# Reordering the Vector engine's opening work in the gating block: split reciprocal of the denominators, phase 0 run ahead of the loop, and a new share of bias additions for GpSimd

A Trainium2 kernel in raw Bass, reviewed for correctness before it was run.

## The reference

~~~python
import numpy as np
import jax
import jax.numpy as jnp
def _softmax(x, axis=-1):
    return jax.nn.softmax(x, axis=axis)
def _gelu(x):
    return jax.nn.gelu(x, approximate=True)
def _silu(x):
    return jax.nn.silu(x)
def _sigmoid(x):
    return jax.nn.sigmoid(x)
def _layernorm(x, axis=-1, eps=1e-05):
    m = jnp.mean(x, axis=axis, keepdims=True)
    v = jnp.var(x, axis=axis, keepdims=True)
    return (x - m) / jnp.sqrt(v + eps)
def _scatter_add(tgt, idx, src, axis=0):
    return tgt.at[idx].add(src)
def _segment_sum(src, seg, n):
    return jax.ops.segment_sum(src, seg, n)
kernel_name = 'mk_gps_d1_gnn_r8_3eda02'
def setup_inputs(seed: int=0):
    np.random.seed(seed)
    _w = jnp.asarray
    def _rec_inputs():
        import jax
        import jax.numpy as jnp
        _gk = jax.random.key(seed)
        x = -0.0003713 + 1 * jax.random.normal(jax.random.fold_in(_gk, 1), (6250, 256), jnp.float32)
        src = jax.random.randint(jax.random.fold_in(_gk, 2), (200000,), 0, 6250, jnp.int32)
        dst = jax.random.randint(jax.random.fold_in(_gk, 3), (200000,), 0, 6250, jnp.int32)
        _o = jnp.argsort(dst, stable=True)
        src = src[_o]
        dst = dst[_o]
        return (x, src, dst)
    x, src, dst = _rec_inputs()
    def _L0_gnn_setup():
        import jax, jax.numpy as jnp
        import numpy as np
        N = 6250
        E = 100000
        H = 8
        C = 32
        HS = H * C
        NEG_SLOPE = 0.2
        EPS = 1e-16
        key = jax.random.key(seed)
        ks = jax.random.split(key, 6)
        x = jax.random.normal(ks[0], (N, HS), dtype=jnp.float32)
        edge_index = jax.random.randint(ks[1], (2, E), 0, N, dtype=jnp.int64)
        W = jax.random.normal(ks[2], (HS, HS), dtype=jnp.float32) * (1.0 / np.sqrt(HS))
        att_src = jax.random.normal(ks[3], (H, C), dtype=jnp.float32) * (1.0 / np.sqrt(C))
        att_dst = jax.random.normal(ks[4], (H, C), dtype=jnp.float32) * (1.0 / np.sqrt(C))
        bias = jax.random.normal(ks[5], (HS,), dtype=jnp.float32) * 0.02
        return {'x': x, 'edge_index': edge_index, 'W': W, 'att_src': att_src, 'att_dst': att_dst, 'bias': bias}
    _L0_gnn_all = _L0_gnn_setup()
    _L0_gnn_in = {k: v for k, v in _L0_gnn_all.items() if k in ('W', 'att_src', 'att_dst', 'bias')}
    del _L0_gnn_all
    def _L0_mix_setup():
        import jax, jax.numpy as jnp
        import numpy as np
        A, Bc, Cc = (0.5, 1.0, 1.0)
        H = 8
        EPS = 1e-12
        def _normalize(t):
            n = jnp.linalg.norm(t, axis=-1, keepdims=True)
            return t / jnp.maximum(n, EPS)
        key = jax.random.key(seed)
        ks = jax.random.split(key, 5)
        B, N, C = (8, 256, 256)
        D = C // H
        x = jax.random.normal(ks[0], (B, N, C), dtype=jnp.float32)
        Wqkv = jax.random.normal(ks[1], (3 * H * D, C), dtype=jnp.float32) * 0.02
        bqkv = jnp.zeros((3 * H * D,), dtype=jnp.float32)
        Wproj = jax.random.normal(ks[2], (C, H * D), dtype=jnp.float32) * 0.02
        bproj = jnp.zeros((C,), dtype=jnp.float32)
        temperature = jnp.ones((1, H, 1, 1), dtype=jnp.float32)
        return {'x': x, 'Wqkv': Wqkv, 'bqkv': bqkv, 'Wproj': Wproj, 'bproj': bproj, 'temperature': temperature}
    _L0_mix_all = _L0_mix_setup()
    _L0_mix_in = {k: v for k, v in _L0_mix_all.items() if k in ('Wqkv', 'bqkv', 'Wproj', 'bproj', 'temperature')}
    del _L0_mix_all
    def _L0_ffn_setup():
        import jax, jax.numpy as jnp
        import numpy as np
        B, S, H, F, E, K = (8, 512, 256, 512, 16, 2)
        EPS = 1e-05
        key = jax.random.key(seed)
        ks = jax.random.split(key, 9)
        sc = 0.02
        return {'x': jax.random.normal(ks[0], (B, S, H), dtype=jnp.float32), 'gate_w': jax.random.normal(ks[1], (H, E), dtype=jnp.float32) * sc, 'gate_b': jnp.zeros((E,), dtype=jnp.float32), 'w1': jax.random.normal(ks[2], (E, H, F), dtype=jnp.float32) * sc, 'b1': jnp.zeros((E, F), dtype=jnp.float32), 'w2': jax.random.normal(ks[3], (E, F, H), dtype=jnp.float32) * sc, 'b2': jnp.zeros((E, H), dtype=jnp.float32), 'gamma': jnp.ones((H,), dtype=jnp.float32), 'beta': jnp.zeros((H,), dtype=jnp.float32)}
    _L0_ffn_all = _L0_ffn_setup()
    _L0_ffn_in = {k: v for k, v in _L0_ffn_all.items() if k in ('gate_w', 'gate_b', 'w1', 'b1', 'w2', 'b2', 'gamma', 'beta')}
    del _L0_ffn_all
    return {'x': x, 'src': src, 'dst': dst, 'L0_gnn_W': _L0_gnn_in['W'], 'L0_gnn_att_src': _L0_gnn_in['att_src'], 'L0_gnn_att_dst': _L0_gnn_in['att_dst'], 'L0_gnn_bias': _L0_gnn_in['bias'], 'L0_mix_Wqkv': _L0_mix_in['Wqkv'], 'L0_mix_bqkv': _L0_mix_in['bqkv'], 'L0_mix_Wproj': _L0_mix_in['Wproj'], 'L0_mix_bproj': _L0_mix_in['bproj'], 'L0_mix_temperature': _L0_mix_in['temperature'], 'L0_ffn_gate_w': _L0_ffn_in['gate_w'], 'L0_ffn_gate_b': _L0_ffn_in['gate_b'], 'L0_ffn_w1': _L0_ffn_in['w1'], 'L0_ffn_b1': _L0_ffn_in['b1'], 'L0_ffn_w2': _L0_ffn_in['w2'], 'L0_ffn_b2': _L0_ffn_in['b2'], 'L0_ffn_gamma': _L0_ffn_in['gamma'], 'L0_ffn_beta': _L0_ffn_in['beta']}
def reference(x, src, dst, L0_gnn_W, L0_gnn_att_src, L0_gnn_att_dst, L0_gnn_bias, L0_mix_Wqkv, L0_mix_bqkv, L0_mix_Wproj, L0_mix_bproj, L0_mix_temperature, L0_ffn_gate_w, L0_ffn_gate_b, L0_ffn_w1, L0_ffn_b1, L0_ffn_w2, L0_ffn_b2, L0_ffn_gamma, L0_ffn_beta):
    import jax
    import jax.numpy as jnp
    def _L0_gnn_ref(x, edge_index, W, att_src, att_dst, bias):
        import jax, jax.numpy as jnp
        import numpy as np
        N = 6250
        E = 100000
        H = 8
        C = 32
        HS = H * C
        NEG_SLOPE = 0.2
        EPS = 1e-16
        src, dst = (edge_index[0], edge_index[1])
        xw = (x @ W).reshape(N, H, C)
        a_src = jnp.einsum('nhc,hc->nh', xw, att_src)
        a_dst = jnp.einsum('nhc,hc->nh', xw, att_dst)
        e = a_src[src] + a_dst[dst]
        e = jax.nn.leaky_relu(e, NEG_SLOPE)
        m = jax.ops.segment_max(e, dst, num_segments=N)
        m = jnp.where(jnp.isfinite(m), m, 0.0)
        ex = jnp.exp(e - m[dst])
        denom = jax.ops.segment_sum(ex, dst, num_segments=N)
        alpha = ex / (denom[dst] + EPS)
        msg = xw[src] * alpha[:, :, None]
        out = jax.ops.segment_sum(msg, dst, num_segments=N)
        out = out.reshape(N, HS) + bias
        return jax.nn.relu(out)
    def _L0_mix_ref(x, Wqkv, bqkv, Wproj, bproj, temperature):
        import jax, jax.numpy as jnp
        import numpy as np
        A, Bc, Cc = (0.5, 1.0, 1.0)
        H = 8
        EPS = 1e-12
        def _normalize(t):
            n = jnp.linalg.norm(t, axis=-1, keepdims=True)
            return t / jnp.maximum(n, EPS)
        B, N, C = x.shape
        D = C // H
        scale = float(D) ** 0.25
        qkv = (x @ Wqkv.T + bqkv).reshape(B, N, 3, H, D)
        qkv = jnp.transpose(qkv, (2, 0, 3, 1, 4))
        q, k, v = (qkv[0], qkv[1], qkv[2])
        q = q * scale
        v1 = jnp.concatenate([jnp.ones((B, H, N, 1), dtype=v.dtype), v], axis=-1)
        qn = _normalize(q) * (scale * temperature)
        kn = _normalize(k) * scale
        vN = v1 / N
        kv_mod = jnp.einsum('bhni,bhnj,bhne->bhije', kn, kn, vN)
        kv = jnp.einsum('bhnd,bhne->bhde', kn, vN)
        vsum = jnp.sum(vN, axis=-2)[:, :, None, :]
        y = A * jnp.einsum('bhni,bhnj,bhije->bhne', qn, qn, kv_mod) + scale ** 2 * Bc * jnp.einsum('bhnd,bhde->bhne', qn, kv) + scale ** 4 * Cc * vsum
        y_norm, y = (y[..., :1], y[..., 1:])
        y = y / y_norm
        out = jnp.transpose(y, (0, 2, 1, 3)).reshape(B, N, H * D)
        return out @ Wproj.T + bproj
    def _L0_ffn_ref(x, gate_w, gate_b, w1, b1, w2, b2, gamma, beta):
        import jax, jax.numpy as jnp
        import numpy as np
        B, S, H, F, E, K = (8, 512, 256, 512, 16, 2)
        EPS = 1e-05
        gate_logits = x @ gate_w + gate_b
        topk_vals, topk_idx = jax.lax.top_k(gate_logits, K)
        topk_w = jax.nn.softmax(topk_vals, axis=-1)
        h = jax.nn.relu(jnp.einsum('bsh,ehf->bsef', x, w1) + b1)
        expert_out = jnp.einsum('bsef,efh->bseh', h, w2) + b2
        sel = jnp.take_along_axis(expert_out, topk_idx[:, :, :, None], axis=2)
        moe = jnp.sum(topk_w[..., None] * sel, axis=2)
        y = x + moe
        mu = jnp.mean(y, axis=-1, keepdims=True)
        var = jnp.var(y, axis=-1, keepdims=True)
        return (y - mu) / jnp.sqrt(var + EPS) * gamma + beta
    edge_index = jnp.stack([src, dst])
    xn = _layernorm(x, axis=-1)
    x = x + _L0_gnn_ref(xn, edge_index, L0_gnn_W, L0_gnn_att_src, L0_gnn_att_dst, L0_gnn_bias) + _L0_mix_ref(xn[None], L0_mix_Wqkv, L0_mix_bqkv, L0_mix_Wproj, L0_mix_bproj, L0_mix_temperature)[0]
    x = x + _L0_ffn_ref(_layernorm(x, axis=-1)[None], L0_ffn_gate_w, L0_ffn_gate_b, L0_ffn_w1, L0_ffn_b1, L0_ffn_w2, L0_ffn_b2, L0_ffn_gamma, L0_ffn_beta)[0]
    return x
_drawn_inputs = setup_inputs
def setup_inputs(seed=0):
    import zlib
    import numpy as np
    out = dict(_drawn_inputs(seed))
    spreads = {'L0_mix_bqkv': (0.0, 0.1),
     'L0_mix_bproj': (0.0, 0.1),
     'L0_mix_temperature': (1.0, 0.6),
     'L0_ffn_gate_b': (0.0, 0.1),
     'L0_ffn_b1': (0.0, 0.714),
     'L0_ffn_b2': (0.0, 0.1),
     'L0_ffn_gamma': (1.0, 0.2),
     'L0_ffn_beta': (0.0, 0.1)}
    factors = {'L0_gnn_bias': 3.544, 'L0_mix_Wqkv': 22.76}
    for name, (base, spread) in spreads.items():
        noise = np.random.default_rng([zlib.crc32(name.encode()), seed]).standard_normal(out[name].shape)
        drawn = base * np.exp(spread * noise) if base else spread * noise
        out[name] = jnp.asarray(drawn.astype(out[name].dtype))
    for name, factor in factors.items():
        out[name] = (out[name] * factor).astype(out[name].dtype)
    return out
~~~

## The kernel before

This version passed the check below.

Parts that the change does not touch are left out, as marked.

~~~python
from contextlib import ExitStack
import concourse.bass as bass
from concourse import mybir
F32 = mybir.dt.float32
BF16 = mybir.dt.bfloat16
I32 = mybir.dt.int32
U32 = mybir.dt.uint32
ALU = mybir.AluOpType
ACT = mybir.ActivationFunctionType
AXX = mybir.AxisListType.X
RMAX = bass.bass_isa.ReduceOp.max
P = 128
N = 6250
E = 200000
D = 256
H = 8
C = D // H
T = 50
NFULL = N // P
NREST = N - NFULL * P
BLOCKS = -(-N // P)
TILES_PER_CHUNK = 4
CHUNK = TILES_PER_CHUNK * P
CHUNKS = 392
STEPS = CHUNKS + BLOCKS - 1
ROW = D + H
V1 = C + 1
DIAGS = C // 2 + 1
HALF = H // 2
FEAT = (DIAGS - 1) * C
FCH = FEAT // P
WRAP = C + DIAGS - 1
NEXP, FF = 16, 512
SLOT_ROWS = 2 * P
SLOT_TILES = (2 * N - NEXP) // SLOT_ROWS + NEXP
EXP_TILES = -(-N // SLOT_ROWS) + 1
SPARE = NEXP * EXP_TILES
XROW = D + 2
NP = T * P
WR = 4
YR = 8
assert SLOT_TILES % WR == 0
LN_EPS = 1e-5
NORM_EPS = 1e-12
TINY = 1e-37
A_COEF, B_COEF, C_COEF = 0.5, 1.0, 1.0
SCALE = float(C) ** 0.25
SLOPE = 0.2
PAD_DST = 1 << 20
R = 4
EARLY = 3
OCT = 8
GT4 = 4
GW = GT4 * P
GROUPS_Q = -(-T // GT4)
LIST_CHUNKS = 8
LIST_TILES = T - 2
SPAN = 4 * OCT
TQ = (GROUPS_Q + 1) * GT4
SCR = 2
FR = 7
PIECES = ("T0 T1 Q0 Q1 P000 P001 P002 P003 G0 P010 P011 P012 P013 G1 P020 P021 P022 P023 N0 P030 P031 P032 P033 N1 S0 P100 P101 P102 P103 "
          "P110 P111 P112 P113 P120 P121 P122 P123 P130 P131 P132 P133 S1 O0 O1").split()
PAIR_STEPS = (((5, 6), (7, 8), (10, 11), (13, 14)), ((17, 18), (19, 20), (21, 22), (23, 24)))
WEIGH_STEPS = ((7, 9, 12, 15), (19, 21, 23, 25))
# ... lines 66 to 102 left out
def gps_layer(nc, x, src, dst, gnn_W, att_src, att_dst, gnn_bias, Wqkv, bqkv, Wproj, bproj, temperature,
              gate_w, gate_b, w1, b1, w2, b2, gamma, beta, out):
    top = ExitStack()
    def sb(name, shape, dt=F32, ctx=None):
        return (ctx or top).enter_context(nc.sbuf_tensor(name, shape, dt))
    def ps(name, shape, ctx):
        return ctx.enter_context(nc.psum_tensor(name, shape, F32))
    def sem(name, ctx=None):
        return (ctx or top).enter_context(nc.semaphore(name))
    with top:
        node_rows = nc.dram_tensor("node_rows", (T * P, ROW), F32).ap()
        xn_turned = nc.dram_tensor("xn_turned", (TQ * P, D), F32).ap()
        src_lists = nc.dram_tensor("src_lists", (P, CHUNKS, TILES_PER_CHUNK), I32).ap()
        dst_pad = nc.dram_tensor("dst_pad", (CHUNKS, CHUNK), I32).ap()
        dst_bc = nc.dram_tensor("dst_bc", (4 * P, CHUNK), BF16).ap()
        slot_x = nc.dram_tensor("slot_x", ((SPARE + 1) * SLOT_ROWS, XROW), F32).ap()
        moe = nc.dram_tensor("moe", (3 * NP + 2 * SLOT_ROWS, D), F32).ap()
        b1_cols = nc.dram_tensor("b1_cols", (NEXP, P, FF // P), F32).ap()
# ... lines 121 to 147 left out
        W_K = D + 2 * H
        HT = FEAT // 2
        GK = HT + 1
        G4 = 4
        SP_ = G4 * P
# ... lines 153 to 158 left out
        TC = TILES_PER_CHUNK
# ... lines 160 to 186 left out
        with ExitStack() as c:
# ... lines 188 to 265 left out
            def _(sp):
# ... lines 267 to 285 left out
                lo = LIST_TILES * LIST_CHUNKS
                sp.dma_start(src_lists[:, lo:full, :], src[lo * CHUNK:full * CHUNK].rearrange("(a p u) -> p a u", p=P, u=u4)).then_inc(scratch_out, 16)
                sp.wait_ge(lists_padded, 16)
                sp.dma_start(src_lists[0:last, full:full + 1, :].rearrange("p a u -> p (a u)"),
# ... lines 290 to 296 left out
                sp.dma_start(bq_col[:], bqkv[0:D].rearrange("(g p) -> p g", p=P), allow_slow_non_contiguous=True).then_inc(t_in, 16)
                sp.wait_ge(copied, len(turns) + 1)
                sp.dma_start(b1_cols.rearrange("e p c -> p e c"), b1_t[:].rearrange("p (e c) -> p e c", e=NEXP)).then_inc(scratch_out, 16)
                for g in range(G4):
# ... lines 301 to 475 left out
        with ExitStack() as c:
# ... lines 477 to 507 left out
            KV_UNITS = 5
# ... lines 509 to 535 left out
            def _(act):
                def normalise(t, s):
                    act.activation(xn[s][:], resid[:, bass.ds(t, 1), :].rearrange("p a f -> p (a f)"), ACT.Identity,
                                   bias=nmr[:, bass.ds(t, 1)], scale=rstd[:, bass.ds(t, 1)]).then_inc(xn_ready, 1)
                def take_xt(t, s):
                    act.wait_ge(xt_in_psum, t + 1)
# ... lines 542 to 544 left out
                def body(t, s):
# ... lines 546 to 548 left out
                    act.copy(a_s[:, bass.ds(t, 1), :], p_row[:, D:D + H].unsqueeze(1))
                    act.copy(adm[:, bass.ds(t, 1), 0:H], p_row[:, ROW:ROW + H].unsqueeze(1)).then_inc(row_ready, 1)
                    act.wait_ge(kv_taken, t + 1)
                    act.activation(sq[:], kv[s][:, 0:D], ACT.Square).then_inc(squared, 1)
# ... lines 553 to 562 left out
                    act.activation(km[s][:].rearrange("p (h e) -> p h e", h=H), kk[s][:, :, 0:C], ACT.Copy,
                                   scale=mask[s][:]).then_inc(masked, 1)
                normalise(0, 0)
                normalise(1, 1)
# ... lines 567 to 643 left out
            def _(dve):
# ... lines 645 to 659 left out
                def body(t, s):
# ... lines 661 to 676 left out
                    dve.drain()
                    dve.reciprocal(nrm[:], nrm[:])
                    dve.drain()
                    dve.scalar_tensor_tensor(out=kk[s][:, :, 0:C], in0=kv[s][:, 0:D].rearrange("p (h e) -> p h e", h=H), scalar=SCALE,
# ... lines 681 to 689 left out
                dve.wait_ge(row_ready, T)
                dve.tensor_reduce(gmax[:], a_s[:].rearrange("p t h -> p h t"), AXX, ALU.max).then_inc(gmax_part, 1)
                dve.wait_ge(summed, T - 2)
                dve.wait_ge(keys_out, T)
                features(T - 1, 1, range(KV_UNITS)).then_inc(dve_feats, 1)
                dve.wait_ge(gmax_turned, 1)
                dve.tensor_reduce(gmax_top[:], p_kv[0:H, 0:P], AXX, ALU.max)
                dve.drain()
                dve.tensor_scalar(gmax_row[:], ones[0:H, :], gmax_top[:], None, ALU.mult).then_inc(gmax_row_set, 1)
                dve.wait_ge(gmax_ready, 1)
                dve.tensor_tensor(shift[:], adm[:, :, 0:H], p_v[:, 0:H].unsqueeze(1).broadcast_to([P, T, H]), ALU.add)
                dve.drain()
                dve.scalar_tensor_tensor(out=adm[:, :, H:2 * H], in0=shift[:], scalar=SLOPE, in1=shift[:], op0=ALU.mult, op1=ALU.max)
                dve.drain()
                for part in range(3):
# ... lines 705 to 766 left out
        with ExitStack() as c:
            msg = [sb(f"msg{i}", [P, TC, ROW], ctx=c) for i in range(2)]
            apart = [sb(f"apart{i}", [P, TC * P], BF16, ctx=c) for i in range(2)]
            sel = [sb(f"sel{i}", [P, TC, P], ctx=c) for i in range(R)]
# ... lines 771 to 813 left out
            NA, ND, NF = len(by_act), len(by_dve), len(squared)
# ... lines 815 to 820 left out
            def bank_free(pe, n, name):
                q = PIECES.index(name)
                same = [m for m in range(q % SCR, len(PIECES), SCR) if m < q]
                old, back = (PIECES[same[-1]], 0) if same else (PIECES[max(range(q % SCR, len(PIECES), SCR))], 1)
                if old in by_act:
                    wait(pe, act_freed, act_count(n - back, old))
# ... lines 827 to 830 left out
            def slot_free(act, n, name):
                f = squared.index(name)
                old, back = (f - FR, 0) if f >= FR else (max(range(f, NF, FR)), 1)
                wait(act, feat_used, (n - back) * NF + (old + 1))
            def p_e(j):
# ... lines 836 to 875 left out
            def _(act):
                def load(n):
                    act.dma_start(qs[:], xn_turned[bass.ts(n, GW), :].rearrange("(t p) f -> p t f", p=P)).then_inc(q_in, 16)
                def select_turned(s, q, j):
                    if j == 0:
                        act.wait_ge(dst_in[q], (s - q * R) * (16 // R // 2) + 16)
                    act.activation(apart[j % 2][:], dst_all[q][:, j, :], ACT.Square, bias=iota_neg[:])
                    act.drain()
                    wait(act, dst_spread, s - R + 1)
                    act.activation(sel_t[j][:], apart[j % 2][:], ACT.Relu, bias=ones[:, 0:1], scale=-1.0).then_inc(sel_t_ready, 1)
                def take_queries(n, g):
                    act.wait_ge(act_filled, act_count(n, f"T{g}"))
                    wait(act, y_scaled, (n - 1) * 2 + g + 1)
                    act.activation(r_norm[g][:], bank(f"T{g}")[:], ACT.Square, bias=bq_col[:, g:g + 1]).then_inc(q_squared, 1)
                    act.activation(q_t[g][:], bank(f"T{g}")[:], ACT.Identity, bias=bq_col[:, g:g + 1]).then_inc(act_freed, 1)
                def invert_lengths(n, g):
                    act.wait_ge(dve_freed, dve_count(n, f"Q{g}"))
                    act.activation(r_norm[g][:], r_norm[g][:], ACT.Ln)
                    act.drain()
                    act.activation(r_norm[g][:], r_norm[g][:], ACT.Exp, scale=-0.5).then_inc(inverted, 1)
                def take_norm(n, g):
                    act.wait_ge(act_filled, act_count(n, f"N{g}"))
                    act.activation(r_norm[g][:], bank(f"N{g}")[:], ACT.Ln, bias=c_col[:]).then_inc(act_freed, 1)
                    act.drain()
                    act.activation(r_norm[g][:], r_norm[g][:], ACT.Exp, scale=-1.0).then_inc(inverted, 1)
                def square(n, name):
                    act.wait_ge(act_filled, act_count(n, name))
# ... lines 903 to 920 left out
                def body(s, k, n, last):
# ... lines 922 to 924 left out
                    wait(act, msg_summed, s - 1)
                    act.activation(msg[j % 2][:, :, D:ROW], lg[j % 2][:], ACT.Exp).then_inc(denom_ready, 1)
                    select_turned(s + 3, (k + 3) // R % 2, (j + 3) % R)
                    if j == 1:
# ... lines 929 to 940 left out
            def _(dve):
# ... lines 942 to 948 left out
                def accumulate(s, j, b):
                    a = acc[:, bass.ds(b, 1), :].rearrange("p a f -> p (a f)")
                    dve.wait_ge(msg_summed, s + 1)
                    dve.tensor_tensor(a, a, p_m[j % 2][:, 0:ROW], ALU.add).then_inc(acc_added, 1)
                def add_mix(n, t2):
                    dve.wait_ge(dve_filled, dve_count(n, f"O{t2}"))
# ... lines 955 to 958 left out
                def clamp_lengths(n, g):
                    dve.wait_ge(dve_filled, dve_count(n, f"Q{g}"))
                    dve.tensor_scalar(r_norm[g][:], bank(f"Q{g}")[:], SCALE * SCALE, NORM_EPS ** 2, ALU.mult, ALU.max).then_inc(dve_freed, 1)
                def scale_q(n, g):
                    dve.wait_ge(inverted, n * 4 + g + 1)
# ... lines 964 to 987 left out
                def body(s, k, n, last):
# ... lines 989 to 1001 left out
                    l = lg[j % 2]
                    dve.tensor_tensor(l[:], g3[:, :, D:ROW], pe3[:, :, 0:H], ALU.add)
                    dve.drain()
                    dve.scalar_tensor_tensor(out=l[:], in0=l[:], scalar=SLOPE, in1=l[:], op0=ALU.mult, op1=ALU.max)
                    dve.drain()
                    dve.tensor_tensor(l[:], l[:], pe3[:, :, H:2 * H], ALU.subtract).then_inc(logit_ready, 1)
# ... lines 1008 to 1024 left out
            def _(pe):
# ... lines 1026 to 1034 left out
                def aggregate(s, j):
# ... lines 1036 to 1039 left out
                    for u in range(TC):
                        mm = pe.matmul(p_m[j % 2][:, 0:ROW], sel[j][:, u, :], msg[j % 2][:, u, :], start=(u == 0), stop=(u == TC - 1))
                    mm.then_inc(msg_summed, 1)
                def project_queries(n, g):
# ... lines 1044 to 1076 left out
                def gram(n, g):
                    pe.wait_ge(q_scaled, n * 2 + g + 1)
                    bank_free(pe, n, f"G{g}")
                    pe.matmul(bank(f"G{g}")[:], w_gram[:, g, :], q_t[g][:], start=True, stop=True).then_inc(dve_filled, 1)
                def norm(n, g):
                    pe.wait_ge(dve_freed, dve_count(n, f"G{g}"))
                    bank_free(pe, n, f"N{g}")
# ... lines 1084 to 1092 left out
                def query(n, k):
# ... lines 1094 to 1106 left out
                    elif k in (12, 15):
                        norm(n, (12, 15).index(k))
                    elif k in (16, 25):
                        sum_far(n, (16, 25).index(k))
# ... lines 1111 to 1128 left out
        SPANS = ((0, 4), (4, 10), (10, 20), (20, 30), (30, 40), (40, T))
        PHASES, TP = len(SPANS), 10
        xl = acc[:, :, 0:D]
        top_w = sb("top_w", [P, T, 2], ctx=late)
        places = sb("places", [P, 2, T], I32, ctx=late)
# ... lines 1134 to 1138 left out
        with ExitStack() as c:
# ... lines 1140 to 1180 left out
            p_l = [ps(f"m_pl{i}", [P, 512], c) for i in range(2)]
            p_r = [ps(f"m_pr{i}", [P, 512], c) for i in range(2)]
            p_e = ps("m_pe", [P, 512], c)
            w_in = sem("m_w_in", c)
            scaled = sem("scaled", c)
            biased = sem("biased", c)
            xl_ready = sem("xl_ready", c)
            x_turned = sem("x_turned", c)
            xt_ready = sem("m_xt_ready", c)
            logits = sem("logits", c)
            logits_taken = sem("logits_taken", c)
            tops = sem("tops", c)
            exps = sem("exps", c)
            cnt_ready = sem("cnt_ready", c)
            ranked = sem("ranked", c)
            tri_ready = sem("tri_ready", c)
            places_ready = sem("places_ready", c)
            ends_ready = sem("ends_ready", c)
            padded = sem("padded", c)
            sent = sem("sent", c)
            ecol_ready = sem("ecol_ready", c)
            erow_in_psum = sem("erow_in_psum", c)
            block = c.enter_context(nc.Block())
            PC = TP * NEXP
            AHEAD, POOL_PHASES = 2, 3
            PARTS = [[(lo, hi)] if hi - lo < 5 else [(lo, (lo + hi) // 2), ((lo + hi) // 2, hi)] for lo, hi in SPANS]
            BIASED = [sum(len(p) for p in PARTS[:ph]) for ph in range(PHASES + 1)]
            def phase_of(u):
                return max(ph for ph in range(PHASES) if SPANS[ph][0] <= 2 * u)
            def pads(eng, experts):
                for e in experts:
                    n = eng.value_load(offs_i[0:1, e:e + 1], min_val=e * EXP_TILES * SLOT_ROWS, max_val=e * EXP_TILES * SLOT_ROWS + N)
                    eng.dma_start(slot_x[bass.ds(n, SLOT_ROWS), :].rearrange("(p a) f -> p a f", p=P), zpad[:]).then_inc(padded, 16)
            @block.sync
            def _(sp):
                sp.dma_start(gw[:], gate_w.rearrange("(c k) e -> k c e", k=P)).then_inc(w_in, 16)
                sp.dma_start(gb[:], bcast_rows(gate_b, NEXP)).then_inc(w_in, 16)
                sp.dma_start(g_b[:], bcast_rows(gamma, D)).then_inc(w_in, 16)
                sp.dma_start(be_b[:], bcast_rows(beta, D)).then_inc(w_in, 16)
                sp.wait_ge(zpad_set, 1)
                sp.dma_start(slot_x[SPARE * SLOT_ROWS:(SPARE + 1) * SLOT_ROWS, :].rearrange("(p a) f -> p a f", p=P), zpad[:]).then_inc(padded, 16)
                sp.wait_ge(ends_ready, 1)
                pads(sp, range(NEXP // 2))
                sp.wait_ge(padded, (NEXP + 1) * 16)
            @block.vector
            def _(dve):
                def scale(ph):
                    for lo, hi in PARTS[ph]:
                        a4 = acc[:, lo:hi, 0:D].rearrange("p t (h e) -> p t h e", h=H)
                        o = dve.tensor_tensor(a4, a4, acc[:, lo:hi, D:ROW].unsqueeze(3).broadcast_to([P, hi - lo, H, C]), ALU.mult)
                        if ph < POOL_PHASES:
                            o.then_inc(scaled, 1)
                def residual(ph):
                    for g, (lo, hi) in enumerate(PARTS[ph]):
                        r, a = resid[:, lo:hi, :], acc[:, lo:hi, 0:D]
                        if ph < POOL_PHASES:
                            dve.wait_ge(biased, BIASED[ph] + g + 1)
                        else:
                            dve.tensor_tensor(a, a, b_gnn[:].unsqueeze(1).broadcast_to([P, hi - lo, D]), ALU.add)
                            dve.drain()
                        dve.scalar_tensor_tensor(out=r, in0=a, scalar=0.0, in1=r, op0=ALU.max, op1=ALU.add)
                    dve.drain()
                    for t in range(*SPANS[ph]):
                        dve.bn_stats(st[:, t, :], resid[:, t, :])
                    if ph + AHEAD < PHASES:
                        scale(ph + AHEAD)
                    dve.drain()
                    span = slice(*SPANS[ph])
                    moments(dve, ag[:, span, :], st[:, span, :])
                    dve.tensor_scalar(rs[:, span], ag[:, span, 1], LN_EPS, None, ALU.add).then_inc(var_ready, 1)
                def norm(ph):
                    span = slice(*SPANS[ph])
                    dve.wait_ge(std_ready, ph + 1)
                    dve.reciprocal(rs[:, span], rs[:, span])
                    dve.drain()
                    dve.scalar_tensor_tensor(out=nm[:, span], in0=ag[:, span, 0], scalar=-1.0, in1=rs[:, span], op0=ALU.mult, op1=ALU.mult).then_inc(shift_ready, 1)
                    dve.tensor_copy(acc[:, span, D:D + 1], own_i[:, span].unsqueeze(2))
                w = acc[:, :, D:ROW]
                dve.tensor_scalar(w, w, TINY, None, ALU.max)
                dve.drain()
                dve.reciprocal(w, w)
                dve.drain()
                for ph in range(AHEAD):
                    scale(ph)
                dve.memset(zpad[:, :, 0:D], 0.0)
                dve.memset(zpad[:, :, D + 1:XROW], -1.0)
                dve.wait_ge(own_set, 1)
                dve.tensor_copy(zpad[:, :, D:D + 1], zpad_i[:].unsqueeze(2)).then_inc(zpad_set, 1)
                dve.memset(keep[:], 1.0)
                dve.memset(toe[:], 0.0)
                dve.memset(zf[:], 0.0)
                dve.tensor_scalar(offs[:], iota_row[:], float(EXP_TILES * SLOT_ROWS), None, ALU.mult)
                dve.drain()
                dve.memset(keep[:, :, 0:1], 0.0)
                dve.wait_ge(w_in, 64)
                def choose(ph):
                    lo, hi = SPANS[ph]
                    span, n = slice(lo, hi), hi - lo
                    dve.wait_ge(logits, hi // 2)
                    dve.tensor_tensor(lgt[:, span, :], p_l[ph % 2][:, 0:n * NEXP].rearrange("p (t e) -> p t e", e=NEXP),
                                      gb[:].unsqueeze(1).broadcast_to([P, n, NEXP]), ALU.add).then_inc(logits_taken, 1)
                    dve.drain()
                    for t in range(lo, hi):
                        dve.max(top8[:, t, :], lgt[:, t, :])
                    dve.drain()
                    for t in range(lo, hi):
                        dve.max_index(idx8[:, t, :], top8[:, t, :], lgt[:, t, :])
                    dve.drain()
                    dve.tensor_copy(idf[:, span, :], idx8[:, span, 0:2])
                    dve.drain()
                    dve.tensor_copy(acc[:, span, D + 1:XROW], idf[:, span, 0:1])
                    for k in range(2):
                        dve.tensor_tensor(oh[k][:, span, :], idf[:, span, k:k + 1].broadcast_to([P, n, NEXP]),
# ... lines 1294 to 1297 left out
                    dve.tensor_tensor(cnt[:, 0:n, :], cnt[:, 0:n, :], valid[:, span].unsqueeze(2).broadcast_to([P, n, NEXP]), ALU.mult).then_inc(cnt_ready, 1)
                def place(ph):
                    lo, hi = SPANS[ph]
                    span, n = slice(lo, hi), hi - lo
                    dve.wait_ge(ranked, ph + 1)
                    dve.tensor_copy(toe[:, :, 0:n].rearrange("p e t -> p t e"), p_r[ph % 2][:, PC:PC + n * NEXP].rearrange("p (t e) -> p t e", e=NEXP))
                    dve.drain()
                    dve.tensor_tensor_scan(run[:].rearrange("p e t -> p (e t)"), keep[:].rearrange("p e t -> p (e t)"),
                                           toe[:].rearrange("p e t -> p (e t)"), 0.0, ALU.mult, ALU.add)
                    dve.drain()
                    dve.tensor_tensor(toe[:, :, 0:n], run[:, :, 0:n], toe[:, :, 0:n], ALU.subtract)
                    dve.drain()
                    dve.tensor_tensor(pos[:, 0:n, :], toe[:, :, 0:n].rearrange("p e t -> p t e"), p_r[ph % 2][:, 0:n * NEXP].rearrange("p (t e) -> p t e", e=NEXP), ALU.add)
                    dve.drain()
                    dve.tensor_tensor(pos[:, 0:n, :], pos[:, 0:n, :], offs[:].unsqueeze(1).broadcast_to([P, n, NEXP]), ALU.add)
                    dve.drain()
                    dve.tensor_tensor(offs[:], offs[:], run[:, :, TP - 1], ALU.add)
                    for k in range(2):
                        dve.tensor_tensor(oh_pos[k][:, 0:n, :], oh[k][:, span, :], pos[:, 0:n, :], ALU.mult)
                    dve.drain()
                    for k in range(2):
                        dve.tensor_reduce(placef[:, k, span], oh_pos[k][:, 0:n, :], AXX, ALU.add)
                    dve.drain()
                    dve.tensor_copy(places[:, :, span], placef[:, :, span]).then_inc(places_ready, 1)
                for ph in range(PHASES + 1):
                    if ph < PHASES:
                        residual(ph)
                    if ph:
                        choose(ph - 1)
                    if ph < PHASES:
                        norm(ph)
                    if ph:
                        place(ph - 1)
                dve.tensor_copy(offs_i[:], offs[0:1, :]).then_inc(ends_ready, 1)
                dve.tensor_tensor(top_w[:, :, 1:2], top8[:, :, 1:2], top8[:, :, 0:1], ALU.subtract).then_inc(tops, 1)
                dve.tensor_scalar(tf[:], iota_row[:], -float(EXP_TILES * SLOT_ROWS), None, ALU.mult)
                dve.drain()
                dve.tensor_tensor(tf[:], offs[:], tf[:], ALU.add)
                dve.drain()
                dve.tensor_scalar(tf[:], tf[:], float(SLOT_ROWS - 1), None, ALU.add)
                dve.drain()
                dve.tensor_copy(ti[:], tf[:])
                dve.drain()
                dve.tensor_scalar(ti[:], ti[:], SLOT_ROWS.bit_length() - 1, None, ALU.arith_shift_right)
                dve.drain()
                dve.tensor_copy(tf[:], ti[:])
                dve.drain()
                dve.tensor_tensor_scan(ends[:], tf[:], zf[:], 0.0, ALU.add, ALU.add)
                dve.drain()
                dve.tensor_tensor(base[:], ends[:], tf[:], ALU.subtract)
                dve.tensor_tensor(used[:], ends[:, NEXP - 1:NEXP], iota_col[:], ALU.is_gt)
                dve.drain()
                dve.tensor_scalar(ecmp[:], base[:], iota_col[:], None, ALU.is_le)
                dve.drain()
                dve.tensor_reduce(ecol[:, 0:1], ecmp[:, 1:NEXP], AXX, ALU.add)
                dve.tensor_tensor(base[:], base[:], ecmp[:], ALU.mult)
                dve.drain()
                dve.tensor_reduce(begin[:], base[:], AXX, ALU.max)
                dve.drain()
                dve.scalar_tensor_tensor(out=begin[:], in0=ecol[:, 0:1], scalar=float(EXP_TILES), in1=begin[:], op0=ALU.mult, op1=ALU.subtract)
# ... lines 1358 to 1366 left out
                dve.drain()
                dve.reciprocal(top_w[:, :, 0:1], top_w[:, :, 0:1])
                dve.drain()
                dve.tensor_tensor(top_w[:, :, 1:2], top_w[:, :, 1:2], top_w[:, :, 0:1], ALU.mult)
# ... lines 1371 to 1375 left out
            def _(act):
# ... lines 1377 to 1380 left out
                def normalise(t):
                    act.activation(xl[:, t, :], resid[:, t, :], ACT.Identity, bias=nm[:, t:t + 1], scale=rs[:, t:t + 1]).then_inc(xl_ready, 1)
                for ph, (lo, hi) in enumerate(SPANS):
                    act.wait_ge(var_ready, ph + 1)
                    act.sqrt(rs[:, lo:hi], rs[:, lo:hi]).then_inc(std_ready, 1)
                    act.wait_ge(shift_ready, ph + 1)
                    for u in range(lo // 2, hi // 2):
                        normalise(2 * u)
                        normalise(2 * u + 1)
                        if u > lo // 2:
                            body(u - 1, (u - 1) % 2)
                    body(hi // 2 - 1, (hi // 2 - 1) % 2)
                act.wait_ge(tops, 1)
                act.activation(top_w[:, :, 1:2], top_w[:, :, 1:2], ACT.Exp).then_inc(exps, 1)
# ... lines 1395 to 1398 left out
            def _(pe):
# ... lines 1400 to 1406 left out
                def gate(u, s):
                    pe.wait_ge(xt_ready, u + 1)
                    ph = phase_of(u)
                    if 2 * u == SPANS[ph][0]:
                        wait(pe, logits_taken, ph - 1)
                    for a in range(2):
                        t = 2 * u + a
                        col = (t - SPANS[ph][0]) * NEXP
                        for k in range(2):
                            mm = pe.matmul(p_l[ph % 2][:, col:col + NEXP], xt[s][:, (2 * a + k) * P:(2 * a + k + 1) * P], gw[:, k, :],
                                           start=(k == 0), stop=(k == 1))
                    mm.then_inc(logits, 1)
                def rank(ph):
                    pe.wait_ge(tri_ready, 1)
                    pe.wait_ge(cnt_ready, ph + 1)
                    wait(pe, places_ready, ph - 1)
                    m = (SPANS[ph][1] - SPANS[ph][0]) * NEXP
                    c2 = cnt[:].rearrange("p t e -> p (t e)")[:, 0:m]
                    pe.matmul(p_r[ph % 2][:, 0:m], tri[:], c2, start=True, stop=True)
                    pe.matmul(p_r[ph % 2][:, PC:PC + m], ones[:], c2, start=True, stop=True).then_inc(ranked, 1)
                pe.wait_ge(w_in, 64)
                for u in range(T // 2):
                    first = 2 * u == SPANS[phase_of(u)][0]
                    if first and u:
                        gate(u - 1, (u - 1) % 2)
                        rank(phase_of(u) - 1)
                    turn(u, u % 2)
                    if not first:
                        gate(u - 1, (u - 1) % 2)
                gate(T // 2 - 1, (T // 2 - 1) % 2)
                rank(PHASES - 1)
                pe.wait_ge(ecol_ready, 1)
                for k in range(2):
                    pe.matmul(p_e[0:1, k * P:(k + 1) * P], ecol[:, k:k + 1], ident[:], start=True, stop=True)
                pe.matmul(p_e[:, 2 * P:3 * P], ones[:], spread_e[:], start=True, stop=True).then_inc(erow_in_psum, 1)
            @block.gpsimd
            def _(pool):
                pool.affine_select(out=tri[:], in_=ones[:], compare_op=ALU.is_ge, fill=0.0, base=-1,
                                   pattern=[[1, P]], channel_multiplier=-1).then_inc(tri_ready, 1)
                pool.iota(zpad_i[:], [[1, SLOT_ROWS // P]], base=2 * NP, channel_multiplier=SLOT_ROWS // P)
                pool.iota(own_i[:], [[2 * P, T]], base=0, channel_multiplier=2).then_inc(own_set, 1)
                def bias(ph):
                    for g, (lo, hi) in enumerate(PARTS[ph]):
                        a = acc[:, lo:hi, 0:D]
                        pool.wait_ge(scaled, BIASED[ph] + g + 1)
                        pool.tensor_tensor(a, a, b_gnn[:].unsqueeze(1).broadcast_to([P, hi - lo, D]), ALU.add).then_inc(biased, 1)
                for ph in range(POOL_PHASES):
                    bias(ph)
                for ph, (lo, hi) in enumerate(SPANS):
                    pool.wait_ge(places_ready, ph + 1)
                    for t in range(lo, min(hi, BLOCKS)):
                        n = P if t < NFULL else NREST
                        pool.wait_ge(xl_ready, t + 1)
                        for k in range(2):
                            pool.indirect_dma_start(slot_x, bass.IndirectOffsetOnAxis(ap=places[0:n, k, t:t + 1], axis=0),
                                                    acc[0:n, t, 0:XROW], None).then_inc(sent, 16)
                pool.wait_ge(sent, 2 * BLOCKS * 16)
        with ExitStack() as c:
            KF = FF // P
            HALVES = SLOT_ROWS // P
            BETA_TILES = 5
            BETA_GROUPS = T // BETA_TILES
            wa = [sb(f"wa{i}", [P, 2, FF], ctx=c) for i in range(WR)]
            wb = [sb(f"wb{i}", [P, KF, D], ctx=c) for i in range(WR)]
            ba = [sb(f"ba{i}", [P, KF], ctx=c) for i in range(WR)]
            bb = [sb(f"bb{i}", [P, D], ctx=c) for i in range(WR)]
            xs = [sb(f"xs{i}", [P, HALVES, XROW], ctx=c) for i in range(WR)]
            not_first = [sb(f"second{i}", [P, HALVES], ctx=c) for i in range(WR)]
            is_pad = [sb(f"is_pad{i}", [P, HALVES], ctx=c) for i in range(WR)]
            token = [sb(f"token{i}", [P, HALVES], I32, ctx=c) for i in range(WR)]
            xst = [sb(f"xst{i}", [P, 2, SLOT_ROWS], ctx=c) for i in range(2)]
            ht = [sb(f"ht{i}", [P, KF, SLOT_ROWS], ctx=c) for i in range(2)]
            ysb = [sb(f"ysb{i}", [P, HALVES, D], ctx=c) for i in range(2)]
            p_x = ps("e_px", [P, 2 * SLOT_ROWS], c)
            p_h = [ps(f"e_ph{i}", [P, KF * SLOT_ROWS], c) for i in range(2)]
            p_y = [ps(f"e_py{i}", [P, HALVES * D], c) for i in range(2)]
            x_in = [sem(f"e_x_in{i}", c) for i in range(WR)]
            w_in = [sem(f"e_w_in{i}", c) for i in range(WR)]
            x_turned = sem("e_x_turned", c)
            xt_ready = sem("e_xt_ready", c)
            hidden = sem("hidden", c)
# ... lines 1488 to 1547 left out
            def _(act):
                def body(t, s):
# ... lines 1550 to 1552 left out
                    for m in range(KF):
                        a = act.activation(ht[s % 2][:, m, :], p_h[s % 2][:, m * SLOT_ROWS:(m + 1) * SLOT_ROWS], ACT.Relu, bias=ba[s][:, m:m + 1])
                    a.then_inc(ht_ready, 1)
                ring(act, SLOT_TILES, WR, body)
# ... lines 1557 to 1600 left out
        with ExitStack() as c:
# ... lines 1602 to 1607 left out
            SUMS, DIAG, LEAD = 4, 5, 3
# ... lines 1609 to 1624 left out
            def _(act):
                def weights(i):
                    if i >= DIAG:
                        act.wait_ge(rows_summed, groups[i - DIAG][-1] + 1)
                    for a, t in enumerate(groups[i]):
                        for k in range(2):
                            d = act.activation(diag[i % DIAG][:, a, k, :], ident[:], ACT.Copy, scale=top_w[:, t, k:k + 1])
                    d.then_inc(diag_ready, 1)
                def spread(i):
                    act.wait_ge(centred, i + 1)
                    for t in groups[i]:
                        o = act.activation(xl[0:rows(t), t, :], xl[0:rows(t), t, :], ACT.Copy, scale=rs[0:rows(t), t:t + 1])
                    o.then_inc(normed, 1)
                for i in range(LEAD):
                    weights(i)
                act.wait_ge(eps_set, 1)
                for i, g in enumerate(groups):
                    act.wait_ge(var_ready, i + 1)
                    act.activation(rs[:, g[0]:g[-1] + 1], ag[:, g[0]:g[-1] + 1, 1], ACT.Sqrt, bias=eps[:]).then_inc(std_ready, 1)
                    if i + LEAD < len(groups):
                        weights(i + LEAD)
                    if i:
                        spread(i - 1)
                spread(len(groups) - 1)
            @block.vector
            def _(dve):
# ... lines 1651 to 1653 left out
                def centre(i):
                    g = groups[i]
                    dve.wait_ge(std_ready, i + 1)
                    dve.reciprocal(rs[:, g[0]:g[-1] + 1], rs[:, g[0]:g[-1] + 1])
                    for a, t in enumerate(g):
                        n = rows(t)
# ... lines 1660 to 1662 left out
                for i, g in enumerate(groups):
# ... lines 1664 to 1670 left out
                    if i:
                        centre(i - 1)
                centre(len(groups) - 1)
            @block.gpsimd
            def _(pool):
                for i, g in enumerate(groups):
                    pool.wait_ge(normed, i + 1)
                    if len(g) == 2 and rows(g[1]) == P:
                        q = xl[:, g[0]:g[1] + 1, :]
                        pool.tensor_tensor(q, q, resid[:, g[0]:g[1] + 1, :], ALU.add).then_inc(ready, 1)
# ... lines 1681 to 1698 left out
            def _(sp):
# ... lines 1700 to 1708 left out
                for i, g in enumerate(groups):
# ... lines 1710 to 1712 left out
                    if i >= 2:
                        store(i - 2)
                for i in range(len(groups) - 2, len(groups)):
                    store(i)
                sp.wait_ge(stored, BLOCKS * 16)
        late.close()
_INS = ['x', 'src', 'dst', 'L0_gnn_W', 'L0_gnn_att_src', 'L0_gnn_att_dst', 'L0_gnn_bias', 'L0_mix_Wqkv',
        'L0_mix_bqkv', 'L0_mix_Wproj', 'L0_mix_bproj', 'L0_mix_temperature', 'L0_ffn_gate_w', 'L0_ffn_gate_b',
        'L0_ffn_w1', 'L0_ffn_b1', 'L0_ffn_w2', 'L0_ffn_b2', 'L0_ffn_gamma', 'L0_ffn_beta']
_OUTS = [((N, D), 'float32')]
def kernel(**inputs):
# ... lines 1724 to 1729 left out
    for name in _INS:
        a = _np.ascontiguousarray(inputs[name])
        arrays[f"in_{name}_dram"] = a
        args.append(nc.dram_tensor(f"in_{name}_dram", a.shape, _mybir.dt.from_np(a.dtype), kind="ExternalInput").ap())
    for i, (shape, dtype) in enumerate(_OUTS):
        args.append(nc.dram_tensor(f"out_{i}_dram", shape, _mybir.dt.from_np(_np.dtype(dtype)), kind="ExternalOutput").ap())
# ... lines 1736 to 1739 left out
~~~

## The change

The change gets the first phase of the residual and layer-norm work to ScalarE and TensorE sooner. VectorE now inverts only the four denominators tiles of phase 0, scales them, adds the bias itself and runs `residual(0)` and `norm(0)` before the larger set-up work. The rest of the denominators are inverted while ScalarE takes the square root. GpSimd adds the bias for phases 1, 2 and 3 instead of 0, 1 and 2, with phase 3 after the sends of phase 0, and later `scale` calls move to the end of each trip.

~~~diff
--- before.py
+++ after.py
@@ -1201,11 +1201,11 @@
             ecol_ready = sem("ecol_ready", c)
             erow_in_psum = sem("erow_in_psum", c)
             block = c.enter_context(nc.Block())
             PC = TP * NEXP
-            AHEAD, POOL_PHASES = 2, 3
+            POOL_PHASES = (1, 2, 3)
             PARTS = [[(lo, hi)] if hi - lo < 5 else [(lo, (lo + hi) // 2), ((lo + hi) // 2, hi)] for lo, hi in SPANS]
-            BIASED = [sum(len(p) for p in PARTS[:ph]) for ph in range(PHASES + 1)]
+            BIASED = [sum(len(PARTS[q]) for q in POOL_PHASES if q < ph) for ph in range(PHASES + 1)]
             def phase_of(u):
                 return max(ph for ph in range(PHASES) if SPANS[ph][0] <= 2 * u)
             def pads(eng, experts):
                 for e in experts:
@@ -1227,24 +1227,22 @@
                 def scale(ph):
                     for lo, hi in PARTS[ph]:
                         a4 = acc[:, lo:hi, 0:D].rearrange("p t (h e) -> p t h e", h=H)
                         o = dve.tensor_tensor(a4, a4, acc[:, lo:hi, D:ROW].unsqueeze(3).broadcast_to([P, hi - lo, H, C]), ALU.mult)
-                        if ph < POOL_PHASES:
+                        if ph in POOL_PHASES:
                             o.then_inc(scaled, 1)
                 def residual(ph):
                     for g, (lo, hi) in enumerate(PARTS[ph]):
                         r, a = resid[:, lo:hi, :], acc[:, lo:hi, 0:D]
-                        if ph < POOL_PHASES:
+                        if ph in POOL_PHASES:
                             dve.wait_ge(biased, BIASED[ph] + g + 1)
                         else:
                             dve.tensor_tensor(a, a, b_gnn[:].unsqueeze(1).broadcast_to([P, hi - lo, D]), ALU.add)
                             dve.drain()
                         dve.scalar_tensor_tensor(out=r, in0=a, scalar=0.0, in1=r, op0=ALU.max, op1=ALU.add)
                     dve.drain()
                     for t in range(*SPANS[ph]):
                         dve.bn_stats(st[:, t, :], resid[:, t, :])
-                    if ph + AHEAD < PHASES:
-                        scale(ph + AHEAD)
                     dve.drain()
                     span = slice(*SPANS[ph])
                     moments(dve, ag[:, span, :], st[:, span, :])
                     dve.tensor_scalar(rs[:, span], ag[:, span, 1], LN_EPS, None, ALU.add).then_inc(var_ready, 1)
@@ -1254,15 +1252,22 @@
                     dve.reciprocal(rs[:, span], rs[:, span])
                     dve.drain()
                     dve.scalar_tensor_tensor(out=nm[:, span], in0=ag[:, span, 0], scalar=-1.0, in1=rs[:, span], op0=ALU.mult, op1=ALU.mult).then_inc(shift_ready, 1)
                     dve.tensor_copy(acc[:, span, D:D + 1], own_i[:, span].unsqueeze(2))
-                w = acc[:, :, D:ROW]
-                dve.tensor_scalar(w, w, TINY, None, ALU.max)
-                dve.drain()
-                dve.reciprocal(w, w)
-                dve.drain()
-                for ph in range(AHEAD):
-                    scale(ph)
+                def invert(lo, hi):
+                    w = acc[:, lo:hi, D:ROW]
+                    dve.tensor_scalar(w, w, TINY, None, ALU.max)
+                    dve.drain()
+                    dve.reciprocal(w, w)
+                    dve.drain()
+                invert(*SPANS[0])
+                scale(0)
+                dve.drain()
+                residual(0)
+                invert(SPANS[0][1], T)
+                norm(0)
+                scale(1)
+                scale(2)
                 dve.memset(zpad[:, :, 0:D], 0.0)
                 dve.memset(zpad[:, :, D + 1:XROW], -1.0)
                 dve.wait_ge(own_set, 1)
                 dve.tensor_copy(zpad[:, :, D:D + 1], zpad_i[:].unsqueeze(2)).then_inc(zpad_set, 1)
@@ -1318,17 +1323,18 @@
                     for k in range(2):
                         dve.tensor_reduce(placef[:, k, span], oh_pos[k][:, 0:n, :], AXX, ALU.add)
                     dve.drain()
                     dve.tensor_copy(places[:, :, span], placef[:, :, span]).then_inc(places_ready, 1)
-                for ph in range(PHASES + 1):
-                    if ph < PHASES:
-                        residual(ph)
-                    if ph:
-                        choose(ph - 1)
-                    if ph < PHASES:
-                        norm(ph)
-                    if ph:
-                        place(ph - 1)
+                for ph in range(1, PHASES):
+                    residual(ph)
+                    choose(ph - 1)
+                    norm(ph)
+                    place(ph - 1)
+                    if ph + 2 < PHASES:
+                        scale(ph + 2)
+                        dve.drain()
+                choose(PHASES - 1)
+                place(PHASES - 1)
                 dve.tensor_copy(offs_i[:], offs[0:1, :]).then_inc(ends_ready, 1)
                 dve.tensor_tensor(top_w[:, :, 1:2], top8[:, :, 1:2], top8[:, :, 0:1], ALU.subtract).then_inc(tops, 1)
                 dve.tensor_scalar(tf[:], iota_row[:], -float(EXP_TILES * SLOT_ROWS), None, ALU.mult)
                 dve.drain()
@@ -1449,18 +1455,20 @@
                     for g, (lo, hi) in enumerate(PARTS[ph]):
                         a = acc[:, lo:hi, 0:D]
                         pool.wait_ge(scaled, BIASED[ph] + g + 1)
                         pool.tensor_tensor(a, a, b_gnn[:].unsqueeze(1).broadcast_to([P, hi - lo, D]), ALU.add).then_inc(biased, 1)
-                for ph in range(POOL_PHASES):
-                    bias(ph)
+                bias(1)
+                bias(2)
                 for ph, (lo, hi) in enumerate(SPANS):
                     pool.wait_ge(places_ready, ph + 1)
                     for t in range(lo, min(hi, BLOCKS)):
                         n = P if t < NFULL else NREST
                         pool.wait_ge(xl_ready, t + 1)
                         for k in range(2):
                             pool.indirect_dma_start(slot_x, bass.IndirectOffsetOnAxis(ap=places[0:n, k, t:t + 1], axis=0),
                                                     acc[0:n, t, 0:XROW], None).then_inc(sent, 16)
+                    if ph == 0:
+                        bias(3)
                 pool.wait_ge(sent, 2 * BLOCKS * 16)
         with ExitStack() as c:
             KF = FF // P
             HALVES = SLOT_ROWS // P
~~~

## The check

The check is the build for the chip, then a run in the instruction-level simulator with its race detector on. The run must end, and the outputs must be finite and agree with the reference within bounds. The ways it can end:

A. it passes
B. a data race: two accesses to the same memory (SBUF, PSUM or DRAM) that nothing orders, a PSUM bank conflict among them
C. a semaphore race: a wait that different increments can meet, or an increment or clear that is not ordered with a wait and can change what the wait sees
D. deadlock or hang: instructions wait on each other for ever, whether the build finds the cycle, the simulator stops, or the run times out
E. NaN or inf turns up in an output or on the way
F. wrong values: finite, but they differ from the reference by more than the check allows
G. a read of memory that was never written or still holds another tile's data, or an access out of bounds
H. the build refuses the kernel: no space, an operand or instruction that the hardware rules do not allow, or a check of the builder such as low-precision accumulation
I. the chip stops the program with an error

## The review, before the run

**`own_i`, the place that deserves the least trust.** GpSimd writes it: `pool.iota(own_i[:], [[2 * P, T]], base=0, channel_multiplier=2).then_inc(own_set, 1)`. VectorE reads it at the end of every `norm(ph)`: `dve.tensor_copy(acc[:, span, D:D + 1], own_i[:, span].unsqueeze(2))`. VectorE's only wait on that semaphore is `dve.wait_ge(own_set, 1)`, between the `zpad` memsets and the `zpad_i` copy.

Before the change, all `norm` calls were in the loop below that wait. Now `norm(0)` runs above it, so the read of `own_i[:, 0:4]` precedes the wait.

Another chain from GpSimd could still order it.
- The old `residual(0)` waited on `biased`, which GpSimd raises after the iota. Phase 0 is no longer in `POOL_PHASES`, so that wait is gone.
- The only VectorE wait before the copy is `dve.wait_ge(std_ready, ph + 1)`. ScalarE raises it from `act.sqrt`, which waits on `var_ready` from VectorE. That loop visibly contains no GpSimd event.
- `tri_ready` goes to TensorE only, and nothing from TensorE reaches VectorE before `choose(0)`.

The write and the read are therefore unordered. By time, the iota probably lands first. GpSimd has one `affine_select` and two small iotas to do. VectorE has about three passes of 1024 elements, `bn_stats`, the moments and a round trip through ScalarE. The values would then be right and no unwritten bytes read, but a detector that follows semaphores still reports the pair.

**`scaled` and `biased` counts.** `PARTS` has 1, 2, 2, 2, 2, 2 entries. `BIASED` is 0, 0, 2, 4, 6, 6, 6. `scale(1)`, `scale(2)` and `scale(3)` raise `scaled` to 2, 4 and 6. `bias(1..3)` waits for 1 to 6 in order, and `residual(1..3)` waits for `biased` 1 to 6. These match.

**Coverage of `scale`.** Phases 0, 1 and 2 run before the loop. Phases 3, 4 and 5 run at the end of trips 1, 2 and 3. Each runs once, before its `residual`.

**Deadlock.** GpSimd reaches `bias(3)` after `places_ready` 1 and `xl_ready` 4. VectorE's `place(0)` is in trip 1, followed by `scale(3)`, and `residual(3)` is in trip 3. `place(0)` needs `rank(0)`, which TensorE runs at u = 2 after `gate(1)`. Nothing there needs `bias(3)`. No cycle.

**Same-engine hazards on VectorE.** `invert` drains after both steps. `scale(0)` is followed by a drain before `residual(0)` adds the bias in place. `scale(4)` and `scale(5)` are drained before VectorE's own bias additions. Removing `scale` from inside `residual` leaves the drain after `bn_stats`.

**`acc` across engines.** `invert(4, T)` ends before `shift_ready` 1, so it precedes ScalarE's first `normalise`. `scale(1)` and `scale(2)` touch tiles 4 to 19 while ScalarE writes tiles 0 to 3. `bias(3)` touches tiles 20 to 29 while sends read tiles 0 to 3. All are disjoint. Column D of tiles 0 to 3 is overwritten only after `scale(0)` has drained.

**Other inputs of the early work.** GpSimd already used `b_gnn` without a load wait in this block, and its load is not among the four `w_in` transfers, so it comes from an earlier block. `gb` is first read in `choose`, after `dve.wait_ge(w_in, 64)`. `zpad_i` is still read after the `own_set` wait.

**PSUM.** Bank use and the waits on `p_l` and `p_r` are unchanged.

**Numerics.** The operations per element are the same, so only order and engine differ.

**Build.** No new dtypes or allocations appear.

Chances: A 6%, B 86%, C 2%, D 1%, E 1%, F 1%, G 2%, H 1%, I 0%.

Forecast: B

## The result

The version failed with a data race.

~~~text
RaceCondition: Single-core race (core 0)
READ(own_i) without proper synchronization with prior op WRITE(own_i) which is Pool instruction #1841, but this READ is only synchronized with Pool instructions through #1838.
Prior Instruction I-58144 :  PL Iota out=[dt.int32@own_i_set:[[50, 128], [1, 50]]] pattern=[[256, 50]] base=0 channel_multiplier=2  update:S[own_set]++1
Current Instruction I-57037 : DVE TensorCopy out=[dt.float32@acc_set+256:[[13200, 128], [264, 4]]] in=[dt.int32@own_i_set:[[50, 128], [1, 4]]] 
~~~

## The repair

A later version passed the same check. Against the failing version:

~~~diff
--- before.py
+++ after.py
@@ -1258,18 +1258,19 @@
                     dve.tensor_scalar(w, w, TINY, None, ALU.max)
                     dve.drain()
                     dve.reciprocal(w, w)
                     dve.drain()
                 invert(*SPANS[0])
                 scale(0)
                 dve.drain()
                 residual(0)
                 invert(SPANS[0][1], T)
+                dve.wait_ge(own_set, 1)
                 norm(0)
                 scale(1)
                 scale(2)
                 dve.memset(zpad[:, :, 0:D], 0.0)
                 dve.memset(zpad[:, :, D + 1:XROW], -1.0)
                 dve.wait_ge(own_set, 1)
                 dve.tensor_copy(zpad[:, :, D:D + 1], zpad_i[:].unsqueeze(2)).then_inc(zpad_set, 1)
                 dve.memset(keep[:], 1.0)
                 dve.memset(toe[:], 0.0)
~~~

## Why

The fault is the position of `norm(0)`. In the changed VectorE block it stands before `scale(1)`, `scale(2)`, the two `zpad` memsets and only then `dve.wait_ge(own_set, 1)`. The last line of `norm(ph)` is `dve.tensor_copy(acc[:, span, D:D + 1], own_i[:, span].unsqueeze(2))`, so the first read of `own_i` comes before the wait on its writer.

The writer is the GpSimd line `pool.iota(own_i[:], [[2 * P, T]], base=0, channel_multiplier=2).then_inc(own_set, 1)`. The message names this pair. The prior instruction is an Iota with pattern `[[256, 50]]` and `update:S[own_set]++1`. The current one is a DVE TensorCopy from `own_i_set`.

The access patterns fix the call. The output is `acc_set+256` with `[264, 4]`: column D = 256 of four tiles, with a row step of D + H = 264. No tile offset is added, so these are tiles 0 to 3. `SPANS[0]` is `(0, 4)`, so this is `norm(0)`.

No other chain orders the two.
- The version before had the `own_set` wait above the loop that called every `norm`.
- It also had `dve.wait_ge(biased, ...)` in `residual(0)`, met by GpSimd additions that follow the iota. With `POOL_PHASES = (1, 2, 3)`, phase 0 takes the `else` branch and waits on nothing from GpSimd.
- The one VectorE wait left before the copy is `std_ready`. ScalarE raises it after `var_ready`, which comes from VectorE.

The tool says the same: VectorE is synchronised with Pool only through #1838, and the write is #1841. If the block's first three Pool instructions, `affine_select` and two iotas, are numbered in sequence, they are #1839 to #1841. VectorE then knew of none of them. That numbering is an inference.

The repair adds one line, `dve.wait_ge(own_set, 1)`, between `invert(SPANS[0][1], T)` and `norm(0)`. The increment sits on the iota itself, so the wait passes only once the write is complete. This is a true ordering of write before read, not a way of quieting the check. It adds no cycle, because the iotas stand before GpSimd's first wait in its block. The later version passed.

The second `dve.wait_ge(own_set, 1)`, before the `zpad_i` copy, stays but is now met already. Removing it should change nothing (not run).

The repair leaves alone the `BIASED` arithmetic, the split `invert`, the move of `scale(3)` to `scale(5)` to the ends of trips, and `bias(3)` after the sends of phase 0. The later version passed with all of them, so they are not faults under this check. The choice of `POOL_PHASES` bears on this fault because it removed a second ordering. Keeping phase 0 on GpSimd would probably also have covered the read (not run).

The message names the write as the prior access and the read as the current one, so the write came first in simulated time. The message reports missing order, not a wrong value.

## On a chip

Harm is possible: the Trainium skill's architecture page says the engines run in parallel and that unsynchronised access to the same memory is a real hazard. If VectorE's copy ran before the iota finished, stale integers could enter column D of the first four tiles, and the code sends those rows to `slot_x`. By the code's order GpSimd has little to do first, so the iota may usually win, but no chip run is shown.

## The review in hindsight

The review named the fault, the letter and the pair of instructions before the run. The deciding step was to ask, for `norm(0)` in its new place, which wait on GpSimd precedes it. It found that "the read of `own_i[:, 0:4]` precedes the wait", and the message's `[264, 4]` access confirms those four tiles.

It then looked for another chain and closed each candidate: `biased` is gone for phase 0, `std_ready` leads back to VectorE itself, and `tri_ready` goes only to TensorE. That kept it from taking the old indirect ordering for granted.

It also separated likely timing from guaranteed order. It judged that the iota would probably land first and that the values would be right, and still forecast a race because nothing enforces the order. Its counts of `scaled` and `biased`, and its check for a cycle through `bias(3)`, agree with the later version, which kept those lines and passed.

## What to carry to other kernels

When a call moves above a wait, list every operand the call reads or writes, including those in its last line, and find the wait that orders each one at the new place. When work moves from one engine to another, the semaphore wait that goes with it may also have ordered unrelated buffers, so check what else that wait covered. A writer on another engine that probably finishes first is not an ordering: the race detector wants a semaphore path from the write to the read.
